# A change to a kernel

A Trainium2 kernel in raw Bass. Each change is traced through the code before it is run; then its result is given, and at the end why.

## The inputs

From the reference program:

~~~python
kernel_name = 'mk_gnn_preln_d4_gnn_r8_44f73b'
~~~

The reference program's inputs, by name, type and shape:

~~~text
x: float32 [5000, 128]
src: int32 [80000]
dst: int32 [80000]
edge_attr_32: float32 [80000, 32]
edge_type_8: int32 [80000]
edge_weight: float32 [80000]
L0_gnn_W: float32 [128, 128]
L0_gnn_W_edge: float32 [32, 128]
L0_gnn_att_src: float32 [128]
L0_gnn_att_dst: float32 [128]
L0_gnn_att_edge: float32 [128]
L0_gnn_bias: float32 [128]
L1_gnn_weight: float32 [128, 128]
L1_gnn_bias: float32 [128]
L2_gnn_W_l1: float32 [256, 128]
L2_gnn_b_l1: float32 [256]
L2_gnn_W_r1: float32 [256, 128]
L2_gnn_W_l2: float32 [256, 256]
L2_gnn_b_l2: float32 [256]
L2_gnn_W_r2: float32 [256, 256]
L2_gnn_W_l3: float32 [128, 256]
L2_gnn_b_l3: float32 [128]
L2_gnn_W_r3: float32 [128, 256]
L2_gnn_W_proj: float32 [128, 256]
L3_gnn_W1: float32 [8, 128, 256]
L3_gnn_root1: float32 [128, 256]
L3_gnn_b1: float32 [256]
L3_gnn_W2: float32 [8, 256, 256]
L3_gnn_root2: float32 [256, 256]
L3_gnn_b2: float32 [256]
L3_gnn_W3: float32 [8, 256, 128]
L3_gnn_root3: float32 [256, 128]
L3_gnn_b3: float32 [128]
~~~

## The kernel

This version passes the check below. Parts that the changes do not touch are left out, as marked.

~~~python
from contextlib import ExitStack
import concourse.bass as bass
from concourse import mybir
from concourse.alu_op_type import AluOpType as ALU
F32, I32, BF16, F16 = mybir.dt.float32, mybir.dt.int32, mybir.dt.bfloat16, mybir.dt.float16
ACT = mybir.ActivationFunctionType
AX = mybir.AxisListType.X
P = 128
N, D, HID = 5000, 128, 256
EDGES, EDIM, RELS = 80000, 32, 8
T = EDGES // P
RQ, RB = 125, 5
BLOCKS = -(-N // P)
NP = BLOCKS * P
# ... lines 15 to 18 left out
TP = 640
LO = 40
ROW = 640
# ... lines 22 to 25 left out
BATCH = 16
# ... lines 27 to 30 left out
QUAD = 4
QWIN = 64
# ... lines 33 to 56 left out
def build(nc, a, out):
    ctx = ExitStack()
    with ctx:
# ... lines 60 to 62 left out
        def sem(name):
            if name not in made:
                made[name] = ctx.enter_context(nc.semaphore(name))
            return made[name]
        X = sb("X", [P, NP])
        ACC_A = sb("ACC_A", [P, 2, NP])
        ACC_B = sb("ACC_B", [P, 2, NP])
        MULTI = sb("MULTI", [P, NP])
        SCR = sb("SCR", [P, 6144])
# ... lines 72 to 75 left out
        WGT = sb("WGT", [P, TP])
# ... lines 77 to 83 left out
        QSEL = sb("QSEL", [P, 4, QUAD, QWIN])
        unit_at = sb("unit_at", [1, 2 * UNITS], I32)
        many = sb("many", [1, 1], I32)
        ones_h = sb("ones_h", [P, P], BF16)
        ident_h = sb("ident_h", [P, P], BF16)
        zeros = sb("zeros", [P, D])
        ident = sb("ident", [P, P])
        ones = sb("ones", [P, P])
# ... lines 92 to 108 left out
        small = sb("small", [P, 3 * BATCH])
# ... lines 110 to 121 left out
        before = sb("before", [P, P])
        watt = sb("watt", [P, 2])
        PS = ctx.enter_context(nc.psum_tensor("PS", [P, 8, 512], F32))
# ... lines 125 to 145 left out
        part_in = SCR[:, 4096:4608].rearrange("p (u c n) -> p u c n", u=2, c=2)
# ... lines 147 to 153 left out
        flatA = ACC_A[:, :, :].rearrange("p c n -> p (c n)")
        flatB = ACC_B[:, :, :].rearrange("p c n -> p (c n)")
# ... lines 156 to 167 left out
        def long_row(at, n=ROW):
            return flatA[0:RQ, at:at + n]
# ... lines 170 to 175 stand in the diff
        row_lo, row_rest, row_below = (flatB[0:RQ, 8192 + k * ROW:8192 + (k + 1) * ROW] for k in range(3))
        logit_part = SCR[:, 4800:4800 + 3 * LO // 2].bitcast(BF16)[0:HI, :].rearrange("p (k l) -> p k l", k=3)
# ... lines 178 to 180 left out
        node_rows = flatA[0:2, 0:NP]
# ... lines 182 to 184 left out
        src_col = SCR[:, 2560:3200]
# ... lines 186 to 189 left out
        digit, digit_low = (MULTI[:, k * TP:k * TP + T] for k in (2, 3))
        rel_row = MULTI[0:RQ, 4 * TP:5 * TP].rearrange("q (b j) -> q b j", b=RB)
# ... lines 192 to 198 stand in the diff
        OFFS = flatB[:, 1280:1280 + SPANS]
        iota_pairs = flatB[:, 1600:1920].bitcast(F16)
# ... lines 201 to 208 left out
        unit_sum = flatB[0:1, 9984:9985]
        unit_whole = FIRST_TILE[:, 0:SPANS]
# ... lines 211 to 217 stand in the diff
        X_h = X[:, :].bitcast(BF16)
        ring_h = ring_flat[:, 0:2560].bitcast(BF16)
        wide = [v.bitcast(BF16).rearrange("p (b f) -> p b f", f=HID) for v in (flatB[:, 0:NP], flatB[:, NP:2 * NP], ACC_A[:, 1, :])]
# ... lines 221 to 233 left out
        PAIR_IN = ACC_A[:, 0, :].bitcast(F16).rearrange("p (u s c) -> p u s c", u=2, s=PER_BLOCK)
# ... lines 235 to 240 left out
        run_back, chosen_back, node = EWT[0:RQ, 0:ROW], REL[0:RQ, 0:ROW], WGT[0:RQ, 0:ROW]
# ... lines 242 to 251 left out
        adst_d = dram("adst_d", (NP,))
        adst_windows = dram("adst_windows", (NP - NEAR + 1, NEAR))
        tab = [dram("tab_l0", (NP, D)), dram("tab_l1", (NP, D)), dram("tab_l2a", (NP, D)),
               dram("tab_l2b", (NP, HID)), dram("tab_l2c", (NP, D)), dram("tab_l3a", (NP * RELS, HID)),
               dram("tab_l3b", (NP * RELS, HID)), dram("tab_l3c", (NP * RELS, D))]
        x_d = [dram(f"x_{n}", (NP, D)) for n in ("in", "l0", "l1", "l2", "l2r")]
        part_d = [dram(f"part_{n}", (NP + P, D)) for n in range(HALF)]
# ... lines 259 to 271 stand in the diff
            for u in range(2):
                body(0, u)
            with eng.Fori(1, GROUPS // 2) as i:
# ... lines 275 to 299 left out
        def block_cols(v, b):
            return v[:, bass.ds(b * P, P)]
# ... lines 302 to 329 left out
        def rounds(eng):
            eng.wait_ge(sem("handed"), HANDED["spans_known"])
            return eng.value_load(spans[0:1, 0:1], min_val=1, max_val=NP // WIN + 2)
        def near_rounds(eng):
            eng.wait_ge(sem("handed"), HANDED["spans_known"])
            return eng.value_load(spans[0:1, 3:4], min_val=1, max_val=NP // NEAR + 2)
        def unit_total(eng):
            eng.wait_ge(sem("handed"), HANDED["units_known"])
# ... lines 338 to 340 left out
        def windows(eng, regs, first, width=WIN):
            eng.load(regs, first)
            return [eng.snap(r, min_val=0, max_val=NP - width) for r in regs]
# ... lines 344 to 352 stand in the diff
        TABLES = {5: (1, 4), 6: (2, 4), 7: (2, 2)}
        HOTS_OF = {0: 0, 5: 1, 6: 2, 7: 3}
# ... lines 355 to 369 left out
        def _(sp):
# ... lines 371 to 410 left out
            sp.wait_ge(sem("handed"), HANDED["base_made"])
# ... lines 412 to 417 left out
            sp.wait_ge(sem("handed"), HANDED["hi_made"])
# ... lines 419 to 470 left out
            sp.wait_ge(sem("handed"), HANDED["wgt_made"])
# ... lines 472 to 488 left out
            sp.wait_ge(sem("handed"), HANDED["src_col"])
# ... lines 490 to 521 left out
            def parts(g):
                if g >= 2:
                    sp.wait_ge(sem("parts_added"), (g - 1) * HALF)
                for n in range(HALF):
                    sp.dma_start(parts_in[:, g % 2, n, :].rearrange("p (b f) -> p b f", f=D),
                                 part_d[n][0:NP, :].rearrange("(p b) f -> p b f", p=P)[:, g * 4:(g + 1) * 4, :]).then_inc(sem(f"parts_in{g % 2}"), 16)
# ... lines 528 to 602 left out
            def store_first(b):
                sp.wait_ge(sem("first_out"), 4 * (b + 1))
                sp.dma_start(tab[5].rearrange("(n h) f -> n (h f)", n=NP)[b * P:(b + 1) * P, :], unit_rows[:, b % 2, :]).then_inc(sem(f"table_out{b % 2}"), 16)
# ... lines 606 to 649 left out
        def _(pool):
            pool.memset(X[:, (BLOCKS - 1) * P:NP], 0.0).then_inc(sem("x_padded"), 1)
# ... lines 652 to 655 left out
            pool.memset(ident[:, :], 0.0).then_inc(sem("ident0"), 1)
            spare_rows = spare[:, :]
            for v, pat, mul in ((iotaW[:, :], [[1, WIN]], 0), (iotaL[:, :], [[1, QWIN]], 0),
                                (iotaR[:, :], [[1, RELS]], 0), (part[:, :], [[0, 1]], 1), (spare_rows, [[0, 1]], 1), (minus_part[:, :], [[0, 1]], -1)):
                pool.iota(v, pat, base=NP if v is spare_rows else 0, channel_multiplier=mul, allow_small_or_imprecise_dtypes=True).then_inc(sem("const"), 1)
            pool.memset(ones[:, :], 1.0).then_inc(sem("const"), 1)
# ... lines 662 to 668 left out
            pool.wait_ge(sem("handed"), HANDED["vrow_made"])
            for c in range(RB):
                v = ea[c % 2].rearrange("p (j f) -> p j f", f=EDIM)
                pool.wait_ge(sem(f"ea_loaded{c % 2}"), 16 * (c // 2 + 1))
                pool.tensor_tensor(v, v, vrow[0:RQ, :].unsqueeze(1).to_broadcast([RQ, P, EDIM]), ALU.mult).then_inc(sem("ea_weighted"), 1)
# ... lines 674 to 687 left out
            def gather(p):
# ... lines 689 to 695 left out
                if p == 5:
                    pool.wait_ge(sem("handed"), HANDED["key_made"])
# ... lines 698 to 752 left out
        def _(act):
# ... lines 754 to 756 left out
            act.wait_ge(sem("handed"), HANDED["watt_made"])
            nc.scalar.copy(vB[:, :], small[0:EDIM, 0:1].to_broadcast([EDIM, P])).then_inc(sem("vB_made"), 1)
# ... lines 759 to 771 left out
            def span_out(n, at, v, stored):
                act.wait_ge(sem("span_mm"), n + 3)
                act.wait_ge(sem(f"span_stored{v}"), stored * 16 + 16)
                nc.scalar.copy(SPAN_OUT[:, v, :].rearrange("p (h c) -> p h c", h=2), PS[:, 6:8, 0:SPAN_COLS // 2]).then_inc(sem("span_out"), 1)
# ... lines 776 to 801 left out
            def block_turned(n, u):
                act.wait_ge(sem("h_turned"), n + 1)
                nc.scalar.copy(part_hid[:, u, 0, :], PS[:, 5, 2 * P:3 * P]).then_inc(sem("ht_made"), 1)
# ... lines 805 to 810 left out
            def unit_rows_out(p, m, k, b, u, r):
# ... lines 812 to 815 left out
                nc.scalar.copy(unit_rows[:, u, m * 512:(m + 1) * 512], PS[:, 6 + m % 2, :]).then_inc(sem("unit_outd" if m % 2 else "unit_outa"), 1)
            def l0(i, u):
                g = 2 * i + u
                act.wait_ge(sem("ln0_mm"), g + 1)
                nc.scalar.copy(node_rows[:, bass.ds(g * GN, GN)], PS[0:2, u, :]).then_inc(sem("asrow_done"), 1)
# ... lines 821 to 831 left out
            def hot(i, s):
                act.wait_ge(sem("hot_abs"), 3 * i + s // 2 + 1)
                nc.scalar.activation(hot_hi[:, s, :], hot_hi[:, s, :], ACT.Relu, bias=ones[0:HI, 0:1], scale=-1.0).then_inc(sem("hot_made"), 1)
            def hots(i):
                distance(i, 0)
                distance(i, 2)
                hot(i, 0)
                distance(i, 4)
                hot(i, 2)
                hot(i, 4)
            act.wait_ge(sem("const"), 10)
            act.wait_ge(sem("handed"), HANDED["quads_rel"])
# ... lines 844 to 847 left out
            act.wait_ge(sem("handed"), HANDED["exp_in"])
            nc.scalar.activation(alpha, alpha, ACT.Exp).then_inc(sem("exp_out"), 1)
            act.wait_ge(sem("zero_made"), 1)
# ... lines 851 to 857 stand in the diff
                    norm_block(nth_block(act, km, k, b, 0), u)
                if j == 11:
                    block_turned(nth_block(act, km, k, b, 0), u)
                if j == 13:
                    act.wait_ge(sem("rows_mm"), nth_block(act, km, k, b, 0) + 1)
                    act.wait_ge(sem(f"tab_out{u}"), nth_pair(act, km, k, r, 0) + 16)
                    nc.scalar.copy(part_out[:, u, 0:D], PS[:, 5, 0:D]).then_inc(sem("rows_out"), 1)
            dense_steps(0, l1_dense)
            with act.Fori(0, km) as k:
                def spread_copy(q):
                    act.wait_ge(sem("b_mm"), k * HALVES + q + 1)
                    nc.scalar.copy(spread_flat, windows_out[0:WIN, :]).then_inc(sem("b_ready"), 1)
                def rows_copy(q, h):
                    act.wait_ge(sem("msg_mm"), k * HALVES + q + 2)
                    nc.scalar.copy(ring[:, h * HALF:(h + 1) * HALF, 0:D], rows_out.rearrange("p (s f) -> p s f", f=D)).then_inc(sem("msg_out"), 1)
# ... lines 873 to 903 left out
            with act.Fori(0, nu) as j:
                act.wait_ge(sem("span_mm"), km * SPANS + j + 3)
                act.wait_ge(sem("unit_stored"), j * 16 + 16)
                nc.scalar.copy(SPAN_OUT[:, 0, :].rearrange("p (h c) -> p h c", h=2), PS[:, 6:8, 0:SPAN_COLS // 2]).then_inc(sem("span_out"), 1)
# ... lines 908 to 911 left out
            for g in range(GROUPS):
# ... lines 913 to 922 left out
                nc.scalar.copy(group_part(0, g), stage[:, u, 0, :]).then_inc(sem("rows_h"), 1)
            def sum_units(conv):
                width = CONVS[conv][0]
                with act.Fori(0, nu) as j:
                    act.wait_ge(sem("unit_mm"), nu * conv + j + 2)
                    act.wait_ge(sem("unit_taken"), nu * conv + j + 1)
                    nc.scalar.copy(unit_out[:, 0:width, :], PS[:, 2, 0:width * SPAN].rearrange("p (c d) -> p c d", c=width)).then_inc(sem("unit_sum"), 1)
# ... lines 930 to 942 left out
            def first_part(conv, b):
                act.wait_ge(sem("rows"), conv * BLOCKS + b + 1)
                dst, width = (wide[0][:, b, :], HID) if conv == 0 else (rows_part(0, b), D)
                nc.scalar.copy(dst, PS[:, 6 + b % 2, 0:width]).then_inc(sem("first_part"), 1)
# ... lines 947 to 952 left out
            for b in range(BLOCKS + 2):
                if b < BLOCKS:
# ... lines 955 to 958 left out
                    nc.scalar.copy(own[:, b % 2, :, :], PS[:, b % 2, HID:2 * HID].rearrange("p (c n) -> p c n", c=2)).then_inc(sem("own"), 1)
# ... lines 960 to 972 left out
            def first_turned(b):
# ... lines 974 to 977 left out
                nc.scalar.copy(part_hid[:, u, 0, :], PS[:, 4, 0:P]).then_inc(sem("first_part"), 1)
            def first_units(b):
# ... lines 980 to 984 left out
                for m in range(4):
# ... lines 986 to 988 left out
                    nc.scalar.copy(unit_rows[:, u, m * 512:(m + 1) * 512], PS[:, 6 + m % 2, :]).then_inc(sem("first_out"), 1)
# ... lines 990 to 998 left out
            def hidden(p, acc, k, b, u, added):
                act.wait_ge(sem("psum_free"), added)
                nc.scalar.activation(part_hid[:, u, :, :], block_cols2(acc, b), ACT.Relu).then_inc(sem("hid_made"), 1)
# ... lines 1002 to 1017 left out
            def e8_dense(j, k, b, u, r, added):
                if j == 0:
                    act.wait_ge(sem("psum_free"), added)
                    act.wait_ge(sem("e8_tr"), nth_block(act, km, k, b, 0) + 1)
                    nc.scalar.copy(part_in[:, u, 0, :], block_cols(ACC_B[:, 0, :], b)).then_inc(sem("hid_made"), 1)
            dense_steps(7, e8_dense)
        @block.vector
        def _(dve):
# ... lines 1026 to 1049 left out
            vec.memset(REL[:, :], -1.0).then_inc(sem("cleared"), 1)
            vec.memset(TYP[:, :], 0.0).then_inc(sem("cleared"), 1)
            vec.memset(SRC[:, T:TP], 0).then_inc(sem("cleared"), 1)
# ... lines 1053 to 1059 stand in the diff
            vec.tensor_copy(dst_f, dst_r).then_inc(sem("dst_f"), 1)
            vec.tensor_copy(src_f, src_r).then_inc(sem("rows_made"), 1)
            vec.tensor_copy(typ_f, typ_r).then_inc(sem("rows_made"), 1)
# ... lines 1063 to 1069 left out
            digits(src_row, long_row(8 * ROW).bitcast(I32), row_lo, row_rest, row_below)
            vec.tensor_tensor(hi_b.rearrange("q b j -> q (b j)"), row_lo, row_below, ALU.subtract).then_inc(sem("handed"), 1)
            dve.wait_ge(sem("dst_f"), 1)
            vec.tensor_reduce(high_f, dst_f, AX, ALU.max).then_inc(sem("dst_f"), 1)
            vec.tensor_reduce(base_f, dst_f, AX, ALU.min).then_inc(sem("handed"), 1)
            dve.wait_ge(sem("handed"), HANDED["base_made"])
# ... lines 1076 to 1082 stand in the diff
                vec.tensor_copy(by_row(v)[:, 4, :], PS[:, 2 * n + 1, 0:RQ]).then_inc(sem("cols_done"), 1)
            link(vec.tensor_copy(rel_row, rel_f))
            link(vec.tensor_copy(tiles_from[0:RQ, :], base_f))
            link(vec.tensor_copy(dst_back, dst_row[:, ::-1]))
            link(vec.tensor_tensor(new_dst[:, 1:ROW], dst_row[:, 1:ROW], dst_row[:, 0:ROW - 1], ALU.not_equal))
            link(vec.tensor_scalar(new_dst[:, 1:ROW], new_dst[:, 1:ROW], NEG, None, ALU.mult))
            link(vec.tensor_tensor(new_dst_back[:, 1:ROW], dst_back[:, 1:ROW], dst_back[:, 0:ROW - 1], ALU.not_equal))
            link(vec.tensor_scalar(new_dst_back[:, 1:ROW], new_dst_back[:, 1:ROW], NEG, None, ALU.mult))
            link(vec.tensor_copy(carry[:, 0:1], dst_row[:, 0:1]))
            link(vec.tensor_copy(carry[:, 1:2], dst_row[:, ROW - 1:ROW]))
# ... lines 1093 to 1103 left out
            dve.sem_inc(sem("handed"), 1)
            dve.wait_ge(sem("turned"), TURNED["vrow_mm"])
            link(vec.tensor_copy(vrow[:, :], PS[:, 6, 0:EDIM]))
            dve.sem_inc(sem("handed"), 1)
            dve.wait_ge(sem("turned"), TURNED["wT_tr"])
# ... lines 1109 to 1126 left out
            def spans_step(g):
# ... lines 1128 to 1151 left out
                    dve.sem_inc(sem("handed"), 1)
                if g == 6:
                    vec.tensor_tensor(QDIFF.rearrange("o (g e) -> o g e", e=QUAD), BASEF.rearrange("o (g e) -> o g e", e=QUAD),
                                      QBASEF[:, :].unsqueeze(2).to_broadcast([1, TP // QUAD, QUAD]), ALU.subtract).then_inc(sem("handed"), 1)
                    dve.wait_ge(sem("turned"), TURNED["ends_tr"])
                    link(vec.tensor_copy(first_dst, PS[0:1, 7, 0:RQ]))
                    link(vec.tensor_copy(last_dst, PS[0:1, 7, P:P + RQ]))
                    dve.sem_inc(sem("handed"), 1)
# ... lines 1160 to 1186 left out
            def round_start(tag, k):
# ... lines 1188 to 1203 left out
                vec.tensor_scalar(to, bases, koff[0:1, :], float(NP - width), ALU.add, ALU.min).then_inc(s, 1)
# ... lines 1205 to 1222 left out
            dve.wait_ge(sem("turned"), TURNED["shift_mm"])
            vec.tensor_tensor(QREL[:, 0:500], REL[:, 0:500], PS[:, 2, 0:500], ALU.add)
            link(vec.tensor_tensor(QREL[:, 500:TP], REL[:, 500:TP], PS[:, 3, 0:TP - 500], ALU.add))
            dve.sem_inc(sem("handed"), 1)
# ... lines 1227 to 1233 left out
            dve.sem_inc(sem("handed"), 1)
            def low_digits(q, s):
                if not isinstance(q, int) or q >= 5:
                    dve.wait_ge(sem("picked"), q - 4)
                vec.tensor_tensor(picks[:, s], iotaL[:, 0:LO].unsqueeze(1).to_broadcast([P, 5, LO]),
                                  cols(SLO, q, 5).unsqueeze(2).to_broadcast([P, 5, LO]), ALU.is_equal).then_inc(sem("pick_hot"), 1)
# ... lines 1240 to 1246 left out
            def hot(i, s):
# ... lines 1248 to 1252 left out
                vec.tensor_scalar(hot_hi[:, s, :], hi_bc[:, s, :], part[0:HI, :], None, ALU.is_equal).then_inc(sem("hot_dve"), 1)
# ... lines 1254 to 1271 left out
            dve.sem_inc(sem("handed"), 1)
            dve.wait_ge(sem("aed_made"), RB)
            dve.wait_ge(sem("turned"), TURNED["asrc_tr"])
            link(vec.memset(adst_row, 0.0))
            ka = near_rounds(dve)
            with dve.Fori(0, ka) as k:
# ... lines 1278 to 1280 left out
                def near(w):
                    vec.scalar_tensor_tensor(in_place[w % 2], rel_row, float(w), ad_win[:, :, w:w + 1].to_broadcast([RQ, RB, P]),
                                             ALU.is_equal, ALU.mult).then_inc(sem("near_step"), 1)
# ... lines 1284 to 1300 left out
                vec.tensor_scalar(tile_at, tiles_from[0:RQ, :], float(NP - NEAR), None, ALU.min).then_inc(sem("ad_at"), 1)
# ... lines 1302 to 1306 left out
            link(vec.tensor_copy(alpha_back, alpha[:, ::-1]))
            link(vec.tensor_tensor_scan(peak, new_dst, alpha, NEG, ALU.add, ALU.max))
            link(vec.tensor_tensor_scan(peak_back, new_dst_back, alpha_back, NEG, ALU.add, ALU.max))
            dve.sem_inc(sem("handed"), 1)
            dve.wait_ge(sem("turned"), TURNED["peaks_tr"])
            link(vec.tensor_tensor(left[:, 1:RQ], PS[0:1, 7, 0:RQ - 1], cut_in[:, 1:RQ], ALU.add))
            link(vec.tensor_tensor(right[:, 0:RQ - 1], PS[0:1, 7, P + 1:P + RQ], cut_in[:, 1:RQ], ALU.add))
            link(vec.memset(right[:, RQ - 1:RQ], NEG))
            link(vec.tensor_copy(right_in, right[:, ::-1]))
            link(vec.tensor_tensor_scan(carried, gate, left, NEG, ALU.add, ALU.max))
            link(vec.tensor_tensor_scan(carried_back, gate_back, right_in, NEG, ALU.add, ALU.max))
            link(vec.tensor_copy(right, carried_back[:, ::-1]))
            dve.sem_inc(sem("handed"), 1)
            dve.wait_ge(sem("turned"), TURNED["carries_tr"])
            link(vec.tensor_copy(carry, PS[0:RQ, 7, 2 * P:2 * P + 2]))
            link(vec.tensor_tensor_scan(peak, new_dst, alpha, carry[:, 0:1], ALU.add, ALU.max))
            link(vec.tensor_tensor_scan(peak_back, new_dst_back, alpha_back, carry[:, 1:2], ALU.add, ALU.max))
# ... lines 1324 to 1329 stand in the diff
            dve.sem_inc(sem("handed"), 1)
            every = ones[:, 0:1]
            dve.wait_ge(sem("span_iota"), 3)
            link(vec.tensor_copy(ones_h[:, :], ones[:, :]))
            link(vec.tensor_copy(ident_h[:, :], ident[:, :]))
            link(vec.memset(KEY[:, T:TP], -1.0e6))
            link(vec.memset(LOW[:, T:TP], 0.0))
            vec.tensor_copy(src_col[:, 0:T], SRC[:, 0:T]).then_inc(sem("handed"), 1)
# ... lines 1338 to 1341 left out
            dve.wait_ge(sem("turned"), TURNED["base_bc"])
# ... lines 1343 to 1352 left out
            dve.sem_inc(sem("handed"), 1)
            dve.wait_ge(sem("turned"), TURNED["spans_tr"])
# ... lines 1355 to 1360 left out
            def span_hots(at, tile, v):
                for e in range(QUAD):
                    vec.tensor_scalar(LOWS[:, v, e, :], iota_low, LOW[:, bass.ds(tile + e, 1)], None, ALU.is_equal)
                for e in range(QUAD):
                    ins = vec.tensor_scalar(PAIRS[:, v, e, :], iota_pairs, KEY[:, bass.ds(tile + e, 1)], OFFS[:, bass.ds(at, 1)], ALU.subtract, ALU.is_equal)
# ... lines 1366 to 1370 left out
            def sums(p, dense):
                c = PASS[p]
                acc, C = c["acc"], chunks(p)
                rounds_reset(f"p{p}")
                with dve.Fori(0, km) as k:
                    kq = dve.snap((km * ORD[p] + k) * QUADS)
                    round_start(f"p{p}", k)
# ... lines 1378 to 1384 stand in the diff
                            .then_inc(sem("s_ready"), 1)
                    def quad(g, s, first):
# ... lines 1387 to 1395 stand in the diff
                        added = dve.snap(kq + TURN // QUAD * i + (CREDIT + 1))
                        if p == 0:
                            dve.load(regs[0:8], TURN_AT[0:1, bass.ds(8 * i, 8)])
                            bases = [dve.snap(x, min_val=0, max_val=NP - QWIN) for x in regs[0:4]]
                            tiles = [dve.snap(x, min_val=0, max_val=T - 1) for x in regs[4:8]]
                        else:
                            bases = windows(dve, regs[0:4], QBASE[0:1, bass.ds(4 * i, 4)], QWIN)
# ... lines 1403 to 1419 left out
            def sums_by_source():
# ... lines 1421 to 1424 left out
                with dve.Fori(0, km) as k:
                    round_start("p1", k)
                    dve.wait_ge(sem("handed"), HANDED["src_col"])
# ... lines 1428 to 1437 left out
                    def half(q, h, uses, landed, late, extra=None):
# ... lines 1439 to 1444 left out
                        for j in range(HALF):
                            vec.scalar_tensor_tensor(twins[:, j, :], src_bc[:, h, j * P:(j + 1) * P], src_col[:, bass.ds(q * HALF + j, 1)],
                                                     before[:, :], ALU.is_equal, ALU.mult).then_inc(c, 1)
                        if landed is not None or q:
                            dve.wait_ge(sem("b_mm"), k * HALVES + q)
                        vec.tensor_tensor(SEL[:, :, :], iotaK[:, :].unsqueeze(1).to_broadcast([P, HALF, WIN]),
                                          cols(REL, q, HALF).unsqueeze(2).to_broadcast([P, HALF, WIN]), ALU.is_equal).then_inc(c, 1)
# ... lines 1452 to 1500 left out
            def block_scale(n):
                dve.wait_ge(sem("std_made"), n + 1)
                vec.reciprocal(rstd[:, 0:1], std[:, 0:1]).then_inc(sem("norm_step"), 1)
                dve.wait_ge(sem("norm_step"), n * 5 + 4)
                vec.scalar_tensor_tensor(shift[:, 0:1], group_mv[:, 0, 0:1], -1.0, rstd[:, 0:1], ALU.mult, ALU.mult).then_inc(sem("norm_step"), 1)
            def l1_dense(j, k, b, u, r, added):
# ... lines 1507 to 1522 stand in the diff
                dve.wait_ge(sem(f"parts_in{g % 2}"), (g // 2 + 1) * (16 * HALF))
                for n in range(HALF):
# ... lines 1525 to 1529 left out
            link(vec.tensor_tensor(unit_count, BEFORE[:, 1:SPANS + 1], FIRST_F[:, 0:SPANS], ALU.subtract))
# ... lines 1531 to 1534 left out
            link(vec.tensor_tensor_scan(unit_upto, ones[0:1, 0:1].to_broadcast([1, SPANS]), unit_count, 0.0, ALU.mult, ALU.add))
            link(vec.tensor_tensor(unit_from, unit_upto, unit_count, ALU.subtract))
# ... lines 1537 to 1539 left out
            dve.sem_inc(sem("handed"), 1)
            dve.wait_ge(sem("turned"), TURNED["units_bc"])
# ... lines 1542 to 1550 left out
            dve.sem_inc(sem("handed"), 1)
            dve.wait_ge(sem("turned"), TURNED["units_tr"])
            link(vec.tensor_copy(unit_at[:, :], PS[0:1, 6, 0:2 * UNITS]))
            dve.sem_inc(sem("handed"), 1)
# ... lines 1555 to 1570 left out
            for g in range(GROUPS):
# ... lines 1572 to 1576 left out
                vec.tensor_tensor(group_part(2, g), rest, group_part(1, g), ALU.subtract).then_inc(sem("rows_split"), 1)
# ... lines 1578 to 1596 left out
            def other_parts(conv, b):
# ... lines 1598 to 1603 left out
                vec.tensor_tensor(part_at[2], rest, part_at[1], ALU.subtract).then_inc(sem("split"), 1)
# ... lines 1605 to 1610 left out
            def summed(b):
# ... lines 1612 to 1616 left out
                vec.tensor_tensor(part_hid[:, u, :, :], PS[:, 4 + u, 0:HID].rearrange("p (c n) -> p c n", c=2), own[:, u, :, :], ALU.add).then_inc(sem("summed"), 1)
# ... lines 1618 to 1624 left out
            def edge_counts(b):
# ... lines 1626 to 1653 left out
                    dve.sem_inc(sem("handed"), 1)
                if b == 21:
                    dve.wait_ge(sem("turned"), TURNED["run_ends_tr"])
# ... lines 1657 to 1677 left out
                    dve.sem_inc(sem("handed"), 1)
                if b == 25:
                    dve.wait_ge(sem("turned"), TURNED["run_carries_tr"])
# ... lines 1681 to 1692 left out
                    dve.sem_inc(sem("handed"), 1)
                if b == 37:
                    dve.wait_ge(sem("turned"), TURNED["counts_tr"])
# ... lines 1696 to 1699 left out
                    vec.scalar_tensor_tensor(SRC[:, 0:T], SRC[:, 0:T], float(RELS), TYP[:, 0:T], ALU.mult, ALU.add).then_inc(sem("handed"), 1)
# ... lines 1701 to 1709 left out
            def fourth_x(b):
# ... lines 1711 to 1725 left out
                vec.reciprocal(rstd[:, 0:1], std[:, 0:1]).then_inc(sem("norm3"), 1)
# ... lines 1727 to 1748 left out
        def _(pe):
            mm = nc.tensor.matmul
# ... lines 1751 to 1763 left out
            nc.tensor.transpose(PS[0:1, 7, P:P + RQ], carry[:, 1:2], ident[0:RQ, 0:RQ]).then_inc(sem("turned"), 1)
            pe.wait_ge(sem("vB_made"), 1)
            mm(PS[:, 6, 0:EDIM], vB[:, :], ident[0:EDIM, 0:EDIM], start=True, stop=True).then_inc(sem("turned"), 1)
# ... lines 1767 to 1769 left out
            ins.then_inc(sem("turned"), 1)
# ... lines 1771 to 1781 left out
            pe.wait_ge(sem("handed"), HANDED["vrow_made"])
            def l0(i, u):
# ... lines 1784 to 1787 left out
                mm(PS[0:2, u, :], watt[:, 0:2], stage2[:, u, 0, :], start=True, stop=True).then_inc(sem("ln0_mm"), 1)
            ahead_loop(pe, lambda i, u: transpose_group(0, i, u), l0)
            pe.wait_ge(sem("handed"), HANDED["quads_diff"])
            mm(PS[:, 2, 0:500], ones[0:1, :], QDIFF[:, 0:500], start=True, stop=True)
            mm(PS[:, 3, 0:TP - 500], ones[0:1, :], QDIFF[:, 500:TP], start=True, stop=True).then_inc(sem("turned"), 1)
            pe.wait_ge(sem("handed"), HANDED["quads_rel"])
            pe.wait_ge(sem("handed"), HANDED["logits_split"])
            pe.wait_ge(sem("asrow_done"), GROUPS)
            pe.wait_ge(sem("handed"), HANDED["ends_kept"])
            def rows_of_logits(i, s):
# ... lines 1798 to 1804 left out
                for j in range(5):
                    for n in range(3):
                        ins = mm(PS[:, s, j * LO:(j + 1) * LO], hot_hi[:, s, j * P:(j + 1) * P], logit_part[:, n, :], start=n == 0, stop=n == 2)
# ... lines 1808 to 1813 left out
            pe.wait_ge(sem("handed"), HANDED["asrc_made"])
            for b in range(RB):
                ins = nc.tensor.transpose(PS[0:RQ, 5 + b // 4, (b % 4) * P:(b % 4 + 1) * P], by_row(ASRC)[:, b, :], ident[:, :])
            ins.then_inc(sem("turned"), 1)
            pe.wait_ge(sem("handed"), HANDED["row_peaks"])
            nc.tensor.transpose(PS[0:1, 7, 0:RQ], peak[:, ROW - 1:ROW], ident[0:RQ, 0:RQ])
            nc.tensor.transpose(PS[0:1, 7, P:P + RQ], peak_back[:, ROW - 1:ROW], ident[0:RQ, 0:RQ]).then_inc(sem("turned"), 1)
# ... lines 1821 to 1827 stand in the diff
            mm(PS[:, 6, 0:500], ones[0:1, :], BASEF[:, 0:500], start=True, stop=True)
            mm(PS[:, 7, 0:T - 500], ones[0:1, :], BASEF[:, 500:T], start=True, stop=True).then_inc(sem("turned"), 1)
            pe.wait_ge(sem("handed"), HANDED["spans_counted"])
            for c in range(3):
                ins = nc.tensor.transpose(PS[0:1, 7, P * (c + 1):P * (c + 2)], count_a[:, c:c + 1], ident[:, :])
            ins.then_inc(sem("turned"), 1)
            km = rounds(pe)
            def span_sums(v):
                for e in range(QUAD):
                    for h in range(2):
                        ins = mm(PS[:, 6 + h, 0:SPAN_COLS // 2], LOWS[:, v, e, :], PAIRS[:, v, e, h * (SPAN_COLS // 2):(h + 1) * (SPAN_COLS // 2)],
# ... lines 1839 to 1844 left out
            def sums(p, dense):
                c = PASS[p]
                C = c["F"] // P
                with pe.Fori(0, km) as k:
# ... lines 1849 to 1852 left out
                    def tile(g, s, e, slot, landed, end):
                        if e % 2 == 0:
                            pe.wait_ge(sem(f"pair_in{slot // 2}"), landed)
                        if e == 0:
                            pe.wait_ge(sem("s_ready"), kr * (QUADS + AHEAD) + g + 1)
                            pe.wait_ge(sem("psum_free"), kq + g + 1)
# ... lines 1859 to 1867 stand in the diff
                        added = pe.snap(kq + TURN // QUAD * i + CREDIT)
                        for j in range(TURN):
                            tile(4 * i + j // QUAD, j // QUAD, j % QUAD, j, kr * (32 * TURNS + 16 * (j < 2)) + i * 32 + 32, QUAD - 1)
# ... lines 1871 to 1879 left out
            def root(w, src, halves, kc, n, u):
                pe.wait_ge(sem("rooted"), n + 1)
                for o in range(halves):
                    for ch in range(kc):
                        lhs = w[:, o * P:(o + 1) * P] if kc == 1 else w[:, ch, o * P:(o + 1) * P]
                        ins = mm(PS[:, 5, HID + o * P:HID + (o + 1) * P], lhs, src[:, u, ch, :], start=ch == 0, stop=ch == kc - 1)
                ins.then_inc(sem("root"), 1)
            def unit(p, m, k, b, u):
# ... lines 1888 to 1890 left out
                for ch in range(kc):
                    at = (ch * units + m) * 512
                    ins = mm(PS[:, 6 + m % 2, :], part_hid[:, u, ch, :], relw[:, at:at + 512], start=ch == 0, stop=ch == kc - 1)
                ins.then_inc(sem("unit"), 1)
# ... lines 1895 to 1901 stand in the diff
                    pe.wait_ge(sem("h_made"), n + 1)
                    nc.tensor.transpose(PS[:, 5, 2 * P:3 * P], part_out[:, u, D:2 * D], ident[:, :]).then_inc(sem("h_turned"), 1)
                if j == 12:
                    pe.wait_ge(sem("ht_made"), n + 1)
                    pe.wait_ge(sem("rows_out"), n + 1)
                    mm(PS[:, 5, 0:P], part_hid[:, u, 0, :], W1[:, :], start=True, stop=True).then_inc(sem("rows_mm"), 1)
            sums(0, l1_dense)
            with pe.Fori(0, km) as k:
                def windows_by_source(q):
                    pe.wait_ge(sem("same_made"), k * HALVES + q + 1)
                    for j in range(HALF):
                        ins = mm(windows_out[0:WIN, j * P:(j + 1) * P], SEL[:, j, :], same[:, j, :], start=True, stop=True)
# ... lines 1914 to 1938 left out
            pe.wait_ge(sem("handed"), HANDED["units_row"])
# ... lines 1940 to 1942 left out
            mm(PS[:, 7, 0:SPANS], ones[0:1, :], unit_from, start=True, stop=True).then_inc(sem("turned"), 1)
            pe.wait_ge(sem("handed"), HANDED["units_col"])
# ... lines 1945 to 1949 left out
            ins.then_inc(sem("turned"), 1)
# ... lines 1951 to 2035 left out
            def second_rows(b):
# ... lines 2037 to 2044 left out
                mm(PS[:, 6 + u, D:2 * D], ones[0:1, :], brow[0:1, 1, :], start=False, stop=True).then_inc(sem("rows"), 1)
            def edge_counts(b):
                if b == 20:
                    pe.wait_ge(sem("handed"), HANDED["ends_made"])
                    for k in range(4):
                        ins = nc.tensor.transpose(PS[0:RELS, 2, k * P:k * P + RQ], ends[:, k * RELS:(k + 1) * RELS], ident[0:RQ, 0:RQ])
                    ins.then_inc(sem("turned"), 1)
                if b == 24:
                    pe.wait_ge(sem("handed"), HANDED["run_carries"])
                    for k, v in enumerate((into, into_back)):
                        ins = nc.tensor.transpose(PS[0:RQ, 2, k * RELS:(k + 1) * RELS], v[:, 0:RQ], ident[0:RELS, 0:RELS])
                    ins.then_inc(sem("turned"), 1)
                if b == 36:
                    pe.wait_ge(sem("handed"), HANDED["counts_made"])
                    for k in range(RB):
                        ins = nc.tensor.transpose(PS[:, 2 + k // 4, (k % 4) * RQ:(k % 4 + 1) * RQ], edge_count[:, k * P:(k + 1) * P], ident[0:RQ, 0:RQ])
                    ins.then_inc(sem("turned"), 1)
# ... lines 2062 to 2073 left out
            def third_turned(b):
# ... lines 2075 to 2078 left out
                nc.tensor.transpose(PS[:, 2 + u, 0:P], part_in[:, u, 0, :], ident[:, :]).then_inc(sem("pre"), 1)
            def third_hidden(b):
# ... lines 2081 to 2084 left out
                nc.tensor.transpose(PS[:, 4, 0:P], part_out[:, u, D:2 * D], ident[:, :]).then_inc(sem("rows"), 1)
            def third_units(b):
# ... lines 2087 to 2095 left out
                for m in range(4):
                    if 4 * b + m >= 2:
                        pe.wait_ge(sem("first_out"), 4 * b + m - 1)
                    mm(PS[:, 6 + m % 2, :], part_hid[:, u, 0, :], relw_first[:, m * 512:(m + 1) * 512], start=True, stop=True).then_inc(sem("first_unit"), 1)
# ... lines 2100 to 2131 left out
            def e8_dense(j, k, b, u, r, added):
                if j == 2:
                    pe.wait_ge(sem("hid_made"), nth_block(pe, km, k, b, 2) + 1)
                    pe.wait_ge(sem("e8_out"), nth_block(pe, km, k, b, 0) + 1)
                    nc.tensor.transpose(PS[:, 4 + u, 0:D], part_in[:, u, 0, :], ident[:, :]).then_inc(sem("e8_tr"), 1)
# ... lines 2137 to 2150 left out
~~~

## The check

Each version is built for the chip and then run in the instruction-level simulator with its race detector on. The run must end, and the outputs must be finite and agree with the reference within bounds. A version can fail by a data race, a semaphore race, a deadlock, NaN or inf, wrong values, a read of memory that it has not written, or a refusal by the build. The simulator fills memory that was never written with NaN and refuses most reads of bytes that still belong to an earlier tile.

## Change 1, to the kernel above

~~~diff
--- before.py
+++ after.py
@@ -170,6 +170,7 @@
         src_row, dst_row = (long_row(k * ROW) for k in (4, 5))
         new_dst, new_dst_back, alpha, alpha_back, peak = (long_row(6912 + k * ROW) for k in range(5))
         adst_row = row_array(8)
+        same_dst, same_dst_back = new_dst, new_dst_back
         ea = [flatB[0:RQ, 4096 * u:4096 * (u + 1)] for u in range(2)]
         peak_back, dst_back, peak_turned = (flatB[0:RQ, 8192 + k * ROW:8192 + (k + 1) * ROW] for k in range(3))
         carry = flatB[0:RQ, 10112:10114]
@@ -192,7 +193,8 @@
         in_place = [MULTI[0:RQ, k * TP:(k + 1) * TP].rearrange("q (b j) -> q b j", b=RB) for k in (2, 3)]
         def edge_row(k):
             return MULTI[0:1, 5 * TP + 64 + P * k:5 * TP + 64 + P * k + RQ]
-        first_dst, last_dst, cut_in, cut_row, gate, gate_back, left, right, right_in, carried, carried_back = (edge_row(k) for k in range(11))
+        first_dst, last_dst, cut_in, cut_row, gate, gate_back, left, right, right_in, carried, carried_back, joined, pass_on, pass_back = \
+            (edge_row(k) for k in range(14))
         relw = X[:, 0:4096]
         relw_first = ACC_A[:, 1, 0:4096]
         KEY, LOW = (flatB[:, k * TP:(k + 1) * TP] for k in range(2))
@@ -211,7 +213,6 @@
         unit_upto = BEFORE[:, 0:SPANS]
         QHOT = SCR[:, 0:512].bitcast(BF16).rearrange("p (s e w) -> p s e w", s=4, e=QUAD)
         row_low, row_high = (SCR[:, 640 + k * TP:640 + k * TP + T].bitcast(I32) for k in range(2))
-        tiny = small[:, 40:41]
         span_from, count_a, count_b = (small[:, 16 + 3 * k:19 + 3 * k] for k in range(3))
         unit_no, unit_span, unit_off, unit_tile = (small[:, 25 + 2 * k:27 + 2 * k] for k in range(4))
         junk_row = SCR[:, 1920:2420]
@@ -259,13 +260,13 @@
         pairs_d = dram("pairs_d", (SPANS, P, SPAN_COLS), F16)
         units_d = dram("units_d", (UNITS, P, SPAN_COLS), F16)
         more_d = [dram(f"more_{c}", (P, width * NP)) for width, c in CONVS]
-        PASS = {0: dict(F=D, wt=WGT, acc=ACC_A, ones=True),
-                5: dict(F=HID, wt=WGT, acc=ACC_B, ones=False),
-                6: dict(F=HID, wt=WGT, acc=ACC_A, ones=False),
-                7: dict(F=D, wt=WGT, acc=ACC_B, ones=False)}
+        PASS = {0: dict(F=D, wt=WGT, acc=ACC_A, degrees=True),
+                5: dict(F=HID, wt=WGT, acc=ACC_B, degrees=False),
+                6: dict(F=HID, wt=WGT, acc=ACC_A, degrees=False),
+                7: dict(F=D, wt=WGT, acc=ACC_B, degrees=False)}
         SPAN_STEPS = (3, 7, 11, 15)
         def chunks(p):
-            return 2 if PASS[p]["F"] == HID or PASS[p]["ones"] else 1
+            return PASS[p]["F"] // P
         def rows_of(v):
             return v.rearrange("(q b j) -> q b j", q=RQ, j=P)
         def group_loop(eng, body):
@@ -344,9 +345,9 @@
         def five(q):
             return BASEK[0:1, bass.ds(q * 8, HALF)]
         HANDED = {name: 1 + n for n, name in enumerate(("hi_made", "base_made", "watt_made", "vrow_made", "spans_known", "quads_diff", "ends_kept", "quads_rel",
-                                                        "logits_split", "asrc_made", "row_peaks", "row_carries", "exp_in", "wgt_made", "src_col",
+                                                        "logits_split", "asrc_made", "row_peaks", "row_carries", "exp_in", "row_sums", "sum_carries", "weighted", "wgt_made", "src_col",
                                                         "spans_counted", "units_row", "units_col", "units_known", "ends_made", "run_carries", "counts_made", "key_made"))}
-        TURNED = {name: 1 + n for n, name in enumerate(("ends_tr", "vrow_mm", "wT_tr", "shift_mm", "asrc_tr", "peaks_tr", "carries_tr", "weights_tr", "base_bc",
+        TURNED = {name: 1 + n for n, name in enumerate(("ends_tr", "vrow_mm", "wT_tr", "shift_mm", "asrc_tr", "peaks_tr", "carries_tr", "sums_tr", "sum_carries_tr", "weights_tr", "base_bc",
                                                         "spans_tr", "units_bc", "units_tr", "run_ends_tr", "run_carries_tr", "counts_tr"))}
         CHUNKS = 16 * (T // 25)
         block = ctx.enter_context(nc.Block())
@@ -851,7 +852,6 @@
             act.wait_ge(sem("turned"), TURNED["weights_tr"])
             nc.scalar.copy(MULTI[:, :], zeros[:, 0:1].to_broadcast([P, NP])).then_inc(sem("exp_out"), 1)
             nc.scalar.copy(ACC_A[:, 0, :], zeros[:, 0:1].to_broadcast([P, NP])).then_inc(sem("exp_out"), 1)
-            nc.scalar.copy(ACC_A[:, 1, :], tiny.to_broadcast([P, NP])).then_inc(sem("exp_out"), 1)
             km = rounds(act)
             def l1_dense(j, k, b, u, r, added):
                 if j == 8:
@@ -1053,7 +1053,6 @@
             vec.memset(EWT[:, :], 0.0).then_inc(sem("cleared"), 1)
             vec.memset(WGT[:, T:TP], 0.0).then_inc(sem("cleared"), 1)
             vec.memset(SLO[:, T:TP], 0.0).then_inc(sem("cleared"), 1)
-            vec.memset(tiny, 1e-16).then_inc(sem("cleared"), 1)
             vec.memset(new_dst[:, 0:1], 0.0).then_inc(sem("cleared"), 1)
             vec.memset(new_dst_back[:, 0:1], 0.0).then_inc(sem("cleared"), 1)
             dve.wait_ge(sem("rows_loaded"), 64)
@@ -1076,7 +1075,7 @@
             dve.wait_ge(sem("dst_f"), 2)
             vec.tensor_tensor(rel_f, dst_f, base_f.unsqueeze(2).to_broadcast([RQ, RB, P]), ALU.subtract).then_inc(sem("rows_made"), 1)
             dve.sem_inc(sem("rows_made"), 1)
-            dve.wait_ge(sem("cleared"), 9)
+            dve.wait_ge(sem("cleared"), 8)
             for n, v in enumerate((SRC, TYP, REL, EWT)):
                 dve.wait_ge(sem("rows_tr"), n + 1)
                 vec.tensor_copy(by_row(v)[:, 0:4, :], PS[:, 2 * n, 0:4 * RQ].rearrange("p (b q) -> p b q", b=4)).then_inc(sem("cols_done"), 1)
@@ -1324,6 +1323,35 @@
             link(vec.tensor_copy(peak_turned, peak_back[:, ::-1]))
             link(vec.tensor_tensor(peak, peak, peak_turned, ALU.max))
             vec.tensor_tensor(alpha, alpha, peak, ALU.subtract).then_inc(sem("handed"), 1)
+            link(vec.tensor_scalar(same_dst, new_dst, 0.0, None, ALU.is_equal))
+            link(vec.tensor_scalar(same_dst_back, new_dst_back, 0.0, None, ALU.is_equal))
+            link(vec.tensor_scalar(joined, cut_in, 0.0, None, ALU.is_equal))
+            link(vec.tensor_scalar(pass_on, gate, 0.0, None, ALU.is_equal))
+            link(vec.tensor_scalar(pass_back, gate_back, 0.0, None, ALU.is_equal))
+            dve.wait_ge(sem("exp_out"), 1)
+            link(vec.tensor_copy(alpha_back, alpha[:, ::-1]))
+            link(vec.tensor_tensor_scan(peak, same_dst, alpha, 0.0, ALU.mult, ALU.add))
+            link(vec.tensor_tensor_scan(peak_back, same_dst_back, alpha_back, 0.0, ALU.mult, ALU.add))
+            dve.sem_inc(sem("handed"), 1)
+            link(vec.memset(left[:, 0:1], 0.0))
+            link(vec.memset(right[:, RQ - 1:RQ], 0.0))
+            dve.wait_ge(sem("turned"), TURNED["sums_tr"])
+            link(vec.tensor_tensor(left[:, 1:RQ], PS[0:1, 7, 0:RQ - 1], joined[:, 1:RQ], ALU.mult))
+            link(vec.tensor_tensor(right[:, 0:RQ - 1], PS[0:1, 7, P + 1:P + RQ], joined[:, 1:RQ], ALU.mult))
+            link(vec.tensor_copy(right_in, right[:, ::-1]))
+            link(vec.tensor_tensor_scan(carried, pass_on, left, 0.0, ALU.mult, ALU.add))
+            link(vec.tensor_tensor_scan(carried_back, pass_back, right_in, 0.0, ALU.mult, ALU.add))
+            link(vec.tensor_copy(right, carried_back[:, ::-1]))
+            dve.sem_inc(sem("handed"), 1)
+            dve.wait_ge(sem("turned"), TURNED["sum_carries_tr"])
+            link(vec.tensor_copy(carry, PS[0:RQ, 7, 2 * P:2 * P + 2]))
+            link(vec.tensor_tensor_scan(peak, same_dst, alpha, carry[:, 0:1], ALU.mult, ALU.add))
+            link(vec.tensor_tensor_scan(peak_back, same_dst_back, alpha_back, carry[:, 1:2], ALU.mult, ALU.add))
+            link(vec.tensor_copy(peak_turned, peak_back[:, ::-1]))
+            link(vec.tensor_tensor(peak, peak, alpha, ALU.subtract))
+            link(vec.scalar_tensor_tensor(peak, peak, 1e-16, peak_turned, ALU.add, ALU.add))
+            link(vec.reciprocal(peak, peak))
+            vec.tensor_tensor(alpha, alpha, peak, ALU.mult).then_inc(sem("handed"), 1)
             dve.wait_ge(sem("turned"), TURNED["weights_tr"])
             link(vec.tensor_copy(by_row(WGT)[:, 0:4, :], PS[:, 0, 0:4 * RQ].rearrange("p (b q) -> p b q", b=4)))
             link(vec.tensor_copy(by_row(WGT)[:, 4, :], PS[:, 1, 0:RQ]))
@@ -1378,7 +1406,7 @@
                     def select(g, s):
                         there = iotaQ[:, :].unsqueeze(1).to_broadcast([P, QUAD, QWIN])
                         at = cols(QREL, g, QUAD).unsqueeze(2).to_broadcast([P, QUAD, QWIN])
-                        hot = QHOT if c["ones"] else QSEL
+                        hot = QHOT if c["degrees"] else QSEL
                         vec.tensor_tensor(hot[:, s, :, :], there, at, ALU.is_equal).then_inc(sem("s_hot"), 1)
                         dve.wait_ge(sem("s_hot"), HOTS_OF[p] * km * (QUADS + AHEAD) + k * (QUADS + AHEAD) + g + 1)
                         vec.tensor_tensor(QSEL[:, s, :, :], hot[:, s, :, :], cols(c["wt"], g, QUAD).unsqueeze(2).to_broadcast([P, QUAD, QWIN]), ALU.mult) \
@@ -1387,9 +1415,9 @@
                         select(g + AHEAD, (s + AHEAD) % 4)
                         dve.wait_ge(sem("mm_done"), kq + g + 2)
                         dve.wait_ge(sem("psum_free"), kq + g + CREDIT)
-                        if c["ones"]:
+                        if c["degrees"]:
                             v = MULTI[:, bass.ds(first, QWIN)]
-                            vec.tensor_tensor(v, v, PS[:, s, 2 * QWIN:3 * QWIN], ALU.add)
+                            vec.tensor_tensor(v, v, PS[:, s, QWIN:2 * QWIN], ALU.add)
                         v = acc[:, 0:C, bass.ds(first, QWIN)]
                         vec.tensor_tensor(v, v, PS[:, s, 0:C * QWIN].rearrange("p (c w) -> p c w", w=QWIN), ALU.add).then_inc(sem("psum_free"), 1)
                     def turn(i, b, u, r):
@@ -1507,16 +1535,13 @@
                 n = nth_block(dve, km, k, b, 0) if j in (1, 5) else None
                 if j == 1:
                     dve.wait_ge(sem("psum_free"), added)
-                    den = part_in[:, u, 1, :]
-                    vec.reciprocal(den, block_cols(ACC_A[:, 1, :], b)).then_inc(sem("mean_step"), 1)
-                    dve.wait_ge(sem("mean_step"), n * 3 + 1)
-                    vec.tensor_tensor(part_in[:, u, 0, :], block_cols(ACC_A[:, 0, :], b), den, ALU.mult).then_inc(sem("mean_step"), 2)
+                    vec.tensor_copy(part_in[:, u, 0, :], block_cols(ACC_A[:, 0, :], b)).then_inc(sem("summed_in"), 1)
                 if j == 5:
                     dve.wait_ge(sem("x_mm"), n + 1)
                     add_old_x(PS[:, 4, 0:P], k, b, u, r, n, 0)
                     block_stats(n, u)
                     block_scale(n)
-            dve.wait_ge(sem("exp_out"), 4)
+            dve.wait_ge(sem("exp_out"), 3)
             sums(0, l1_dense)
             sums_by_source()
             def add_parts(g):
@@ -1821,7 +1846,13 @@
             pe.wait_ge(sem("handed"), HANDED["row_carries"])
             nc.tensor.transpose(PS[0:RQ, 7, 2 * P:2 * P + 1], carried, ident[0:1, 0:1])
             nc.tensor.transpose(PS[0:RQ, 7, 2 * P + 1:2 * P + 2], right, ident[0:1, 0:1]).then_inc(sem("turned"), 1)
-            pe.wait_ge(sem("exp_out"), 1)
+            pe.wait_ge(sem("handed"), HANDED["row_sums"])
+            nc.tensor.transpose(PS[0:1, 7, 0:RQ], peak[:, ROW - 1:ROW], ident[0:RQ, 0:RQ])
+            nc.tensor.transpose(PS[0:1, 7, P:P + RQ], peak_back[:, ROW - 1:ROW], ident[0:RQ, 0:RQ]).then_inc(sem("turned"), 1)
+            pe.wait_ge(sem("handed"), HANDED["sum_carries"])
+            nc.tensor.transpose(PS[0:RQ, 7, 2 * P:2 * P + 1], carried, ident[0:1, 0:1])
+            nc.tensor.transpose(PS[0:RQ, 7, 2 * P + 1:2 * P + 2], right, ident[0:1, 0:1]).then_inc(sem("turned"), 1)
+            pe.wait_ge(sem("handed"), HANDED["weighted"])
             for b in range(RB):
                 ins = nc.tensor.transpose(PS[:, b // 4, (b % 4) * RQ:(b % 4 + 1) * RQ], alpha[:, b * P:(b + 1) * P], ident[0:RQ, 0:RQ])
             ins.then_inc(sem("turned"), 1)
@@ -1859,9 +1890,8 @@
                         hot = QSEL[:, s, e, :]
                         for ch in range(C):
                             ins = mm(PS[:, s, ch * QWIN:(ch + 1) * QWIN], ring[:, slot, ch * P:(ch + 1) * P], hot, start=e == 0 and ch == 0, stop=e == end, skip_group_check=True)
-                        if c["ones"]:
-                            mm(PS[:, s, QWIN:2 * QWIN], ones[:, :], hot, start=False, stop=e == end, skip_group_check=True)
-                            ins = mm(PS[:, s, 2 * QWIN:3 * QWIN], ones_h[:, :], QHOT[:, s, e, :], start=False, stop=e == end, skip_group_check=True)
+                        if c["degrees"]:
+                            ins = mm(PS[:, s, QWIN:2 * QWIN], ones_h[:, :], QHOT[:, s, e, :], start=False, stop=e == end, skip_group_check=True)
                         if e == end:
                             ins.then_inc(sem("mm_done"), 1)
                     def turn(i, b, u, r):
@@ -1895,7 +1925,7 @@
             def l1_dense(j, k, b, u, r, added):
                 n = nth_block(pe, km, k, b, 0) if j in (4, 11, 12) else None
                 if j == 4:
-                    pe.wait_ge(sem("mean_step"), n * 3 + 3)
+                    pe.wait_ge(sem("summed_in"), n + 1)
                     mm(PS[:, 4, 0:P], part_in[:, u, 0, :], W0[:, :], start=True, stop=False)
                     mm(PS[:, 4, 0:P], ones[0:1, :], brow[0:1, 0, :], start=False, stop=True).then_inc(sem("x_mm"), 1)
                 if j == 11:
~~~

### Trace

1. The hunks, in order.
 - Views: `same_dst, same_dst_back` alias `new_dst, new_dst_back`, and three more edge rows are added in `MULTI`. `tiny` goes.
 - `PASS`: key `ones` becomes `degrees`, and `chunks(p)` becomes F/128.
 - `HANDED` gains row_sums, sum_carries, weighted. `TURNED` gains sums_tr, sum_carries_tr.
 - Scalar: the fill of `ACC_A[:, 1, :]` goes, so `exp_out` ends at 3 here.
 - Vector setup: one memset goes, and `cleared` is awaited at 8.
 - Vector: a new block of segmented sums normalises `alpha` per edge.
 - Vector sums: degrees are read from PSUM columns 64:128.
 - Vector l1_dense: reciprocal and multiply become a copy, `mean_step` becomes `summed_in`, and the `exp_out` wait is 3.
 - Tensor: two more transpose pairs into bank 7, a wait on "weighted", the fp32 ones matmul removed, and the degree matmul moved.

2. Space. `edge_row(13)` starts at 5*640 + 64 + 128*13 = 4928 and ends at 5053. BLOCKS = 40, so NP = 5120 and the row fits. Rows 11 to 13 cover 4672:5053 on partition 0. `rel_row` ends at 3200 and `in_place` at 2560, so neither meets them. The scalar zeroing of `MULTI` waits for weights_tr, which follows "weighted", so it comes after every new read.

3. `handed` by count. Vector increments after exp_in are `sem_inc` (row_sums), `sem_inc` (sum_carries), `then_inc` on the final multiply (weighted), and the existing `sem_inc` after the WGT copies (wgt_made). This is the order of the names, and all other waits go through the dictionary. `turned`: each new transpose pair increments once, before the weights transposes. That order also matches.

4. Is there a cycle? Vector increments exp_in, then waits `exp_out` 1. Scalar's Exp needs exp_in only, so it runs. Vector increments row_sums and waits sums_tr; Tensor has waited for row_sums only. Sum_carries follows the same pattern. Tensor then waits for "weighted", which Vector raises before its own weights_tr wait. Scalar's zero fills wait for weights_tr. The final Vector wait `exp_out` 3 is met by Exp, the `MULTI` fill and the `ACC_A[:, 0, :]` fill. No cycle among the printed lines.

5. `cleared` by count: REL, TYP, SRC tail, EWT, WGT tail, SLO tail, new_dst, new_dst_back. That is eight, as the wait says.

6. Does the first alpha read meet finished data? `alpha - peak` is not linked, but Exp waits on its increment and Vector waits `exp_out` 1 before `alpha_back` is copied. The interposed comparisons write new_dst, new_dst_back and the edge rows only, and the scans reading those had finished through `link`. The lines defining `link` are left out; the printed chains use it for dependent operations. The Trainium skill's Vector engine page warns that back-to-back dependent Vector operations need a wait, so it is relevant that every dependent operation here is inside `link` or follows a semaphore.

7. Bank 7. Vector's reads of the peaks and carries are linked and precede row_sums, so Tensor's next writes to bank 7 come later. The carries at columns 256:258 are written after sum_carries, which follows the linked reads of the end sums. Vector's `carry` copy is linked before "weighted", and the following base_bc matmul into banks 6 and 7 comes after Tensor's wait on it. No same-bank overlap appears.

8. WAR on `peak`, `carried`, `right`. Earlier transposes of these ended before peaks_tr and carries_tr, both awaited. The second round's `peak` scan overwrites after sum_carries_tr; sums_tr was awaited long before.

9. Arithmetic of the scan. new_dst is 0 (or -0) within a run and NEG at a start, so `is_equal 0.0` gives 1 and 0. Column 0 was memset to 0, giving 1, so a carry enters at the first edge. State = state * same + alpha restarts at each run. Worked case: values 2, 3, 4 in one run give forward 2, 5, 9 and backward 9, 7, 4; forward + backward - alpha = 9, 9, 9. Adding 1e-16 and taking the reciprocal gives alpha/(sum + 1e-16).

10. Across rows. left[r] = end sum of r-1 times joined[r]; carried[r] = pass_on[r] * carried[r-1] + left[r]. left[0] is memset to 0 and right[RQ-1] to 0, replacing old contents. A boundary that cuts gives joined = 0. `gate` is built in omitted lines; the printed max scan uses it as 0 for "keep" and a negative penalty otherwise, and its zero test agrees with that, even for a doubled penalty. Backward uses the reversed array the same way.

11. Is every input of the five comparisons written? `gate` and `gate_back` were already read whole by the old scans. `cut_in` was read in printed code only at 1:RQ, whereas the new `joined` reads 0:RQ. The lines that write `cut_in` are left out, so its element 0 cannot be settled. joined[0] is never consumed, so only a complaint about the read itself could arise.

12. Sums of pass 0. `ACC_A[:, 1, :]` is no longer filled. With C = 1, Vector touches `acc[:, 0:1, ...]`, whose fill is still covered by `exp_out` 3. In l1_dense nothing reads chunk 1 any more. Pass 6 uses both chunks, but pass 0 had already left totals in them, so that pass needed its own initialisation anyway.

13. PSUM flags. For e = 0 the feature matmul has start=True and clears the bank's bits. The degree matmul with start=False at columns 64:128 finds them clear and overwrites; e = 1 to 3 accumulate. The Trainium skill's PSUM page gives this idiom for disjoint columns. The last matmul at e == end is the degree one and carries `mm_done`. Vector reads `QWIN:2 * QWIN`, the same columns. Both operands are bf16.

14. l1_dense. The copy raises `summed_in` by 1 per block, and Tensor waits n + 1: block 0 waits 1, block 39 waits 40. `part_in[:, u, 0, :]` is rewritten two blocks later, after Vector's j == 5 wait on `x_mm` n + 1. The removed `mean_step` wait guarded `den` only, and `den` is gone. The `psum_free` wait still orders the accumulators. Nodes without edges keep 0, as 0/1e-16 did.

15. Operands: all new Vector operations are fp32 with at most one PSUM input, plus immediate or [P, 1] scalars as in the earlier scans. Omitted lines naming `tiny`, `c["ones"]`, `mean_step` or `exp_out` cannot be checked.

16. Weighing: no certain fault was found. The riskiest new access is `cut_in` element 0, which no printed line closes. Next is the normalised `alpha` read by the weights transposes, closed by `pe.wait_ge(sem("handed"), HANDED["weighted"])`. The forecast is a pass, with an unwritten read as the remaining risk.

Verdict before the run: it passes the check (chance of passing: 77 in 100).

### Result

The version read memory that it had not written, or went out of bounds.

~~~text
RuntimeError: Attempt to read data for sbuf tensor MULTI (id: 9) accessed memory that's partially uninitialized
~~~

## Trying a fix

Step 11 found this access: the partially uninitialized read of MULTI fits `cut_in` element 0, likely never written. Only `joined[:, 1:RQ]` is consumed, so the comparison must take columns 1:RQ of both views. Initialising an unused element would only add a write.

~~~diff
--- before.py
+++ after.py
@@ -1326,5 +1326,5 @@
             link(vec.tensor_scalar(same_dst, new_dst, 0.0, None, ALU.is_equal))
             link(vec.tensor_scalar(same_dst_back, new_dst_back, 0.0, None, ALU.is_equal))
-            link(vec.tensor_scalar(joined, cut_in, 0.0, None, ALU.is_equal))
+            link(vec.tensor_scalar(joined[:, 1:RQ], cut_in[:, 1:RQ], 0.0, None, ALU.is_equal))
             link(vec.tensor_scalar(pass_on, gate, 0.0, None, ALU.is_equal))
             link(vec.tensor_scalar(pass_back, gate_back, 0.0, None, ALU.is_equal))
~~~

The patched comparison reads the 124 elements that the earlier maximum pass already read, and writes exactly those that `left` and `right` later consume. `gate` and `gate_back` were read whole before the change. No semaphore count or space total moves. The remaining risk is a later fault that the stopped run hid, such as a left-out line that uses a removed name or count, or an ordering that `link` does not supply. Chance of passing: 87 in 100.

The patched version passed the check.

The pass confirms that element 0 of `cut_in` was the only unwritten input that stopped the run; the try had inferred this, marked as likely, since the lines that write `cut_in` are left out. The patch cures the unwritten read itself and gives up nothing: no order is added, and the per-edge normalisation stays whole. No other printed line needs the same mend. The patched version was not run on a chip.

## Why change 1 failed

The deciding rule is the check's own: a Vector operation's read of memory that the version has not written fails, whether or not its result is used. Before the change the slices `cut_in[:, 1:RQ]` kept the printed reads off element 0, which has no boundary before it.

Only the checker objects. By the code, whatever the comparison left in `joined` element 0 would reach no later operation. No chip run is shown.

The trace in hindsight. Step 11 found the place and left the matter open, and step 16 forecast a pass with it as "the remaining risk". The unused result was given weight, though the check refuses the read itself. The printed consumers, which take `cut_in[:, 1:RQ]`, pointed to an array defined from index 1, as did `new_dst[:, 1:ROW]`, whose element 0 needed its own memset; no such memset for `cut_in` is printed.

Step 12 is right that pass 0 "had already left totals" in `ACC_A` chunk 1: before the change `chunks(0)` was 2. The initialisation of pass 6 itself stands in lines left out. Step 14's "block 39 waits 40" assumes that `n` equals the block number; `n` comes from `nth_block`, which also takes `km` and `k` and whose definition is left out.

To carry over. When an added operation reads elements of a view that earlier code did not read, find the write of each of them, element 0 of a row read from index 1 included; that the result is never used does not excuse the read under a check for unwritten memory.
